# A change to a kernel

A Trainium2 kernel in raw Bass. Each change is traced through the code before it is run; then its result is given, and at the end why.

## The inputs

The reference program's inputs, by name, type and shape:

~~~text
x: float32 [2, 1024, 256]
ctx_512: float32 [2, 64, 128]
g_xattn: float32 [2]
g_ffn: float32 [2]
L0_xattn_ln1_g: float32 [256]
L0_xattn_ln1_b: float32 [256]
L0_xattn_ln2_g: float32 [256]
L0_xattn_ln2_b: float32 [256]
L0_xattn_a1_wq: float32 [16, 256, 32]
L0_xattn_a1_wk: float32 [16, 256, 32]
L0_xattn_a1_wv: float32 [16, 256, 32]
L0_xattn_a1_li1_w: float32 [512, 256]
L0_xattn_a1_li1_b: float32 [256]
L0_xattn_a1_lnx_g: float32 [256]
L0_xattn_a1_lnx_b: float32 [256]
L0_xattn_a1_lny_g: float32 [256]
L0_xattn_a1_lny_b: float32 [256]
L0_xattn_a1_ln3_g: float32 [256]
L0_xattn_a1_ln3_b: float32 [256]
L0_xattn_a1_li2_w: float32 [256, 1024]
L0_xattn_a1_li2_b: float32 [1024]
L0_xattn_a1_li3_w: float32 [1024, 256]
L0_xattn_a1_li3_b: float32 [256]
L0_xattn_a2_wq: float32 [16, 256, 32]
L0_xattn_a2_wk: float32 [16, 128, 32]
L0_xattn_a2_wv: float32 [16, 128, 32]
L0_xattn_a2_li1_w: float32 [512, 256]
L0_xattn_a2_li1_b: float32 [256]
L0_xattn_a2_lnx_g: float32 [256]
L0_xattn_a2_lnx_b: float32 [256]
L0_xattn_a2_lny_g: float32 [128]
L0_xattn_a2_lny_b: float32 [128]
L0_xattn_a2_ln3_g: float32 [256]
L0_xattn_a2_ln3_b: float32 [256]
L0_xattn_a2_li2_w: float32 [256, 1024]
L0_xattn_a2_li2_b: float32 [1024]
L0_xattn_a2_li3_w: float32 [1024, 256]
L0_xattn_a2_li3_b: float32 [256]
L0_ffn_wqkv: float32 [2, 256, 1536]
L0_ffn_q_scale: float32 [2, 64]
L0_ffn_k_scale: float32 [2, 64]
L0_ffn_wo: float32 [2, 512, 256]
L0_ffn_ln_g: float32 [2, 256]
L0_ffn_ln_b: float32 [2, 256]
L0_ffn_w1: float32 [2, 256, 1364]
L0_ffn_b1: float32 [2, 1364]
L0_ffn_w2: float32 [2, 682, 256]
L0_ffn_b2: float32 [2, 256]
L1_xattn_Wq: float32 [256, 256]
L1_xattn_bq: float32 [256]
L1_xattn_Wk: float32 [128, 256]
L1_xattn_bk: float32 [256]
L1_xattn_Wv: float32 [128, 256]
L1_xattn_bv: float32 [256]
L1_xattn_Wo: float32 [256, 256]
L1_xattn_bo: float32 [256]
L1_ffn_norm_weight: float32 [256]
L1_ffn_router_weight: float32 [16, 256]
L1_ffn_router_bias: float32 [16]
L1_ffn_fc1_weight: float32 [16, 1024, 256]
L1_ffn_fc1_bias: float32 [16, 1024]
L1_ffn_fc2_weight: float32 [16, 256, 1024]
L1_ffn_fc2_bias: float32 [16, 256]
~~~

## The kernel

This version passes the check below. Parts that the changes do not touch are left out, as marked.

~~~python
def build(nc, io, out):
    import concourse.bass as bass
    from concourse import mybir
    from collections import namedtuple
    from contextlib import ExitStack
    F32, F16, BF16, U32, I32 = mybir.dt.float32, mybir.dt.float16, mybir.dt.bfloat16, mybir.dt.uint32, mybir.dt.int32
    ALU = mybir.AluOpType
    ACT = mybir.ActivationFunctionType
    X = mybir.AxisListType.X
    P = 128
    B, N, D = io["x"].shape
    TOK = B * N
    NT = TOK // P
    TPB = N // P
    J = 4
    G = NT // J
    GW = J * P
    KD = D // P
    EPS = 1e-5
    def signals(phase, names, last=True):
        sems = []
        for n in names.split():
            sems.append(nc.alloc_semaphore(f"{phase}_{n.lstrip('@')}"))
            if not n.startswith("@"):
                nc.gpsimd.sem_inc(sems[-1], 1)
        if last:
            nc.all_engine_barrier()
        return namedtuple("Signals", names.replace("@", ""))(*sems)
# ... lines 29 to 31 left out
    def sb(name, shape, dt=F32, where=None):
        return (where or stack).enter_context(nc.sbuf_tensor(name, shape, dt))
    def ps(name, shape, where, dt=F32):
        return where.enter_context(nc.psum_tensor(name, shape, dt))
# ... lines 36 to 39 left out
    with stack:
# ... lines 41 to 45 left out
        gate = sb("gate", [P, 4])
        H1, _, D1 = io["L0_xattn_a1_wq"].shape
        HD = H1 * D1
        MC = HD // P
# ... lines 50 to 70 left out
            def ahead(sp, sem, name, width, norm):
                count = dealt_rows(sp, sem, w1, io[name + "li1_w"], width)
                sp.dma_start(w2[:], io[name + "li2_w"].rearrange("(k p) n -> p k n", p=P)).then_inc(sem, 16)
                sp.dma_start(w3[:], io[name + "li3_w"].rearrange("(k p) n -> p k n", p=P)).then_inc(sem, 16)
                sp.dma_start(b1[:], rows(io[name + "li1_b"])).then_inc(sem, 16)
                sp.dma_start(b3[:], rows(io[name + "li3_b"])).then_inc(sem, 16)
                if norm:
                    sp.dma_start(ng[:], rows(io["L0_xattn_ln2_g"])).then_inc(sem, 16)
                    sp.dma_start(nb[:], rows(io["L0_xattn_ln2_b"])).then_inc(sem, 16)
                with nc.allow_non_contiguous_dma(reason="small vectors by channel"):
                    sp.dma_start(b2[:], chan(io[name + "li2_b"])).then_inc(sem, 16)
                    sp.dma_start(aff[:, 0, :], chan(io[name + "ln3_g"])).then_inc(sem, 16)
                    sp.dma_start(aff[:, 1, :], chan(io[name + "ln3_b"])).then_inc(sem, 16)
                return count + (144 if norm else 112)
# ... lines 85 to 87 left out
        CT, CD = io["ctx_512"].shape[1:]
# ... lines 89 to 98 left out
            def ahead(sp, sem):
                sp.dma_start(y[:], io["ctx_512"].rearrange("b t c -> (b t) c")).then_inc(sem, 16)
                sp.dma_start(wk[:], wk_ap).then_inc(sem, 16)
                sp.dma_start(wv[:], wv_ap).then_inc(sem, 16)
                sp.dma_start(wq[:], wq_ap.rearrange("(k p) n -> p k n", p=P)).then_inc(sem, 16)
                with nc.allow_non_contiguous_dma(reason="small vectors by channel"):
                    if x_affine:
                        sp.dma_start(aff[:, 0, :], chan(x_affine[0])).then_inc(sem, 16)
                        sp.dma_start(aff[:, 1, :], chan(x_affine[1])).then_inc(sem, 16)
                        sp.dma_start(yaff[:, 0:1], chan(y_affine[0])).then_inc(sem, 16)
                        sp.dma_start(yaff[:, 1:2], chan(y_affine[1])).then_inc(sem, 16)
                    if biases:
                        sp.dma_start(bq[:], chan(biases[0])).then_inc(sem, 16)
                        sp.dma_start(bk[:], chan(biases[1])).then_inc(sem, 16)
                if biases:
                    sp.dma_start(bv[:], rows(biases[2])).then_inc(sem, 16)
                return 64 + (64 if x_affine else 0) + (48 if biases else 0)
# ... lines 116 to 134 left out
        with ExitStack() as c:
# ... lines 136 to 161 left out
            with nc.Block() as block:
# ... lines 163 to 194 left out
                def _(pool):
# ... lines 196 to 200 left out
                    pool.affine_select(out=ident[:], in_=ident[:], compare_op=ALU.not_equal, fill=1.0,
                                       base=0, pattern=[[-1, P]], channel_multiplier=1).then_inc(s.ident_done, 1)
# ... lines 203 to 299 left out
                def _(act):
# ... lines 301 to 310 left out
                    def affine(g):
# ... lines 312 to 314 left out
                        for k in range(KD):
                            act.activation(xTs[g % 2][:, k, :], zps[k][:], ACT.Identity, bias=aff[:, 1, k:k + 1],
                                           scale=aff[:, 0, k:k + 1]).then_inc(s.affine_done, 1)
                        for k in range(KD):
                            act.activation(yTs[g % 2][:, k, :], zps[k][:], ACT.Identity, bias=aff[:, 3, k:k + 1],
                                           scale=aff[:, 2, k:k + 1]).then_inc(s.affine_done, 1)
                    def high_part(g, n):
# ... lines 322 to 325 left out
                        act.activation(parts[:, t, 0, m, :], pps[n % 6][:], ACT.Copy,
                                       scale=SCALE1 if t == 0 else 1.0).then_inc(s.hi_done, 1)
# ... lines 328 to 353 left out
                def _(pe):
# ... lines 355 to 364 left out
                    def project(g, n):
                        pe.wait_ge(s.affine_done, g * 4 + (2 if n < 4 else 4))
                        last = g * 12 + n - 6
                        if last >= 0:
                            if last % 12 < 8:
                                pe.wait_ge(s.lo_done, last // 12 * 8 + last % 12 + 1)
                            else:
                                pe.wait_ge(s.v_done, last // 12 * 4 + last % 12 - 7)
                        if g == 0 and n % 4 == 0:
                            pe.wait_ge((s.wq_in, s.wk_in, s.wv_in)[n // 4], 16)
                        for k in range(KD):
                            if n < 4:
                                mm = pe.matmul(pps[n % 6][:], wq[:, k, n * P:(n + 1) * P], xTs[g % 2][:, k, :],
                                               start=(k == 0), stop=(k == KD - 1))
                            elif n < 8:
                                mm = pe.matmul(pps[n % 6][:], wk[:, k, (n - 4) * P:(n - 3) * P], yTs[g % 2][:, k, :],
                                               start=(k == 0), stop=(k == KD - 1))
                            else:
                                mm = pe.matmul(pps[n % 6][:], yTs[g % 2][:, k, (n - 8) * P:(n - 7) * P], wv[:, k, :],
                                               start=(k == 0), stop=(k == KD - 1))
                        mm.then_inc(s.proj_done, 1)
# ... lines 386 to 392 left out
        with ExitStack() as c:
# ... lines 394 to 399 left out
            after = sb("after", [P, P], F32, c)
# ... lines 401 to 406 left out
            HB = N // 2
# ... lines 408 to 429 left out
            with nc.Block() as block:
# ... lines 431 to 586 left out
                def _(pool):
                    pool.memset(after[:], 0.0).then_inc(s.cleared, 1)
                    pool.wait_ge(s.cleared, 1)
                    pool.affine_select(out=after[:], in_=after[:], compare_op=ALU.is_ge, fill=1.0,
                                       base=0, pattern=[[1, P]], channel_multiplier=-1).then_inc(s.after_ready, 1)
# ... lines 592 to 603 left out
                        pool.tensor_tensor(blk, blk, after[:], ALU.mult).then_inc(s.masked, 1)
            release(s)
# ... lines 606 to 612 stand in the diff
            NW = HQ * CT
            NP2 = H // 2
            WIDE = 2 * DK
            NC = P // WIDE
# ... lines 617 to 625 stand in the diff
                nmax = sb(phase + "nmax", [P, 2, H], F32, c)
                NPB = 4
                prob = sb(phase + "prob", [P, NPB, H * CT], F32, c)
                pT = sb(phase + "pT", [P, 2, H * CT], F32, c)
                total = sb(phase + "total", [P, 2, H], F32, c)
                rinv = sb(phase + "rinv", [P, 2, H], F32, c)
                sps = [ps(f"{phase}s{i}", [P, H * CT], c) for i in range(2)]
                zps = ps(phase + "z_ps", [P, KD * P], c)
# ... lines 634 to 640 stand in the diff
                QPAIR = sum(1 for n in range(LEAD_Q + 1) if n % J < MC)
                def z_bank(t):
                    return ops[:, 0:KD * P] if t % 2 and t < ZPAIR else zps[:]
                def q_bank(n):
                    return tps[:] if chunk(n) % 2 and chunk(n) < QPAIR else qps[:]
                def live(t):
                    return 0 <= t < NT
                def chunk(n):
                    return n // J * MC + n % J
                def asked(n):
                    return live(n) and n % J < MC
                START = -LEAD_X - 1
                HALF, HH = P // 2, HQ // 2
# ... lines 654 to 657 left out
                def spot(r):
                    m, place = 2 * r // HQ, 2 * r % HQ
                    return (place // HH * MC * HH + m * HH + place % HH) // 2
# ... lines 661 to 667 stand in the diff
                            pool.wait_ge(s.x_moments, t - ready + 1)
                            pool.tensor_scalar(xvar[:, t:t + 1], xmo[:, t, 1:2], EPS, None, ALU.add).then_inc(s.x_var, 1)
                            pool.wait_ge(s.x_var, t - ready + 1)
                            pool.tensor_tensor(xrs[:, t:t + 1], xvar[:, t:t + 1], power[:, 0:1], ALU.pow).then_inc(s.x_rstd, 1)
                        def share(t):
                            pool.wait_ge(s.rinv_done, t + 1)
                            for half in range(2):
# ... lines 675 to 684 stand in the diff
                    def _(dve):
                        def statistics(t):
                            r = t % AHEAD
                            dve.bn_stats(xst[:, r, :], src(t)).then_inc(s.x_stats, 1)
                            dve.wait_ge(s.x_stats, t - ready + 1)
                            dve.bn_aggr(xmo[:, t, :], xst[:, r, :]).then_inc(s.x_moments, 1)
                        def normalise(t):
# ... lines 692 to 695 left out
                            dve.tensor_scalar(z[:, t % 2, :], src(t), xmo[:, t, 0:1], xrs[:, t:t + 1],
                                              ALU.subtract, ALU.mult).then_inc(s.z_done, 1)
                        def heads(buf):
                            return buf.rearrange("p (h t) -> p h t", h=H)
                        def top(t):
# ... lines 701 to 705 left out
                            dve.tensor_tensor(heads(prob[:, t % NPB, :]), heads(sps[t % 2][:]),
                                              nmax[:, t % 2, :].unsqueeze(2).to_broadcast([P, H, CT]),
# ... lines 708 to 725 left out
                    def _(act):
# ... lines 727 to 731 left out
                        def exponent(t):
                            act.wait_ge(s.prob_ready, t + 1)
                            act.activation(prob[:, t % NPB, :], prob[:, t % NPB, :], ACT.Exp, scale=scale).then_inc(s.exp_done, 1)
                        def outputs(t):
                            act.wait_ge(s.pv_done, t + 1)
# ... lines 737 to 742 stand in the diff
                            if g >= 2:
                                act.wait_ge(s.q_done, (g - 1) * MC)
                            act.copy(xT[:, g % 2, :, j * P:(j + 1) * P],
                                     z_bank(t).rearrange("p (k t) -> p k t", k=KD)).then_inc(s.xT_done, 1)
                        def queries(n):
# ... lines 748 to 751 left out
                            if biases:
                                act.activation(qT[:, g % 2, m, :], q_bank(n), ACT.Identity, bias=bq[:, m:m + 1]).then_inc(s.qT_done, 1)
                            else:
                                act.copy(qT[:, g % 2, m, :], q_bank(n)).then_inc(s.qT_done, 1)
                        for it in range(START, NT - 3):
# ... lines 757 to 763 left out
                                inputs(it + LEAD_X)
                            if live(it - 1):
# ... lines 766 to 771 stand in the diff
                        exponent(NT - 2)
                        exponent(NT - 1)
# ... lines 774 to 782 stand in the diff
                        outputs(NT - 1)
                    @block.tensor
                    def _(pe):
                        def turn_probs(t, half):
                            pe.wait_ge(s.shared, 2 * t + half + 1)
                            if t == 0 and half == 0:
                                pe.wait_ge(s.qT_done, QPAIR)
# ... lines 790 to 799 left out
                            for r in range(NP2 // 2):
                                at = (half * NP2 // 2 + r) * P
                                mm = pe.transpose(turned(t, half)[:, r * P:(r + 1) * P], prob[:, t % NPB, at:at + P], ident[:])
                            mm.then_inc(s.p_turned, 1)
                        def turn_z(t):
                            pe.wait_ge(s.z_done, t + 1)
                            if t >= 2:
                                pe.wait_ge(s.xT_done, t - 1 if t <= ZPAIR else t)
# ... lines 808 to 810 left out
                        def project(n):
                            g, m = n // J, n % J
                            pe.wait_ge(s.xT_done, J * g + J)
                            if chunk(n) >= 2:
                                pe.wait_ge(s.qT_done, chunk(n) - 1 if chunk(n) < QPAIR else chunk(n))
                            for k in range(KD):
                                mm = pe.matmul(q_bank(n), wq[:, k, m * P:(m + 1) * P], xT[:, g % 2, k, :],
                                               start=(k == 0), stop=(k == KD - 1))
                            mm.then_inc(s.q_done, 1)
                        def weigh(t):
                            b = t // TPB
                            pe.wait_ge(s.pT_done, 2 * t + 2)
                            if t == 0:
                                pe.wait_ge(s.xT_done, ZPAIR)
                            else:
                                pe.wait_ge(s.out_done, t)
                            for m in range(MC):
                                for a in range(NC):
                                    r = a * MC + m
                                    mm = pe.matmul(ops[a * WIDE:(a + 1) * WIDE, m * P:(m + 1) * P],
# ... lines 831 to 836 stand in the diff
                            if t >= 2:
                                pe.wait_ge(s.prob_ready, t - 1)
                            for m in range(MC):
                                for e in range(2):
                                    at = (e * MC + m) * HH * CT
                                    mm = pe.matmul(sps[t % 2][:, at:at + HH * CT],
# ... lines 843 to 846 left out
                        for it in range(START, NT - 3):
# ... lines 848 to 851 left out
                            if asked(it + LEAD_Q):
                                project(it + LEAD_Q)
                            if live(it - 1):
                                turn_probs(it - 1, 1)
                            if live(it + LEAD_S):
# ... lines 857 to 869 stand in the diff
                        weigh(NT - 1)
# ... lines 871 to 873 left out
        INNER = HL * DL
# ... lines 875 to 878 left out
        wo = ores[:, 3, :].rearrange("p (m n) -> p m n", n=D)
# ... lines 880 to 882 left out
        def attention_ahead(l):
            def load(sp, sem):
# ... lines 885 to 889 left out
                sp.dma_start(wo, io["L0_ffn_wo"][l].rearrange("(m p) n -> p m n", p=P)).then_inc(sem, 16)
                return 96
            return load
        def tails_and_cross(weights, cross):
            w1, w2, w3, b1, b3, ng, nb, b2, aff = weights
# ... lines 895 to 897 left out
            H = H1
# ... lines 899 to 902 left out
            HALF, HH = P // 2, HQ // 2
            AHEAD, NPB = 4, 4
            LEAD_X, LEAD_Q, LEAD_S = 11, 7, 3
            with ExitStack() as c:
# ... lines 907 to 973 left out
                with nc.Block() as block:
# ... lines 975 to 986 left out
                    def _(pool):
                        def base(w, g, j):
                            if g > 0 and j == 0:
                                pool.wait_ge(w.x1_done, g * 2)
                            if w is s2 and g == 0 and j == 0:
                                pool.wait_ge(s2.w_in, W_IN)
                                pool.wait_ge(s1.x1_done, G * 2)
                            pool.tensor_tensor(xb[:, j, :], x0res[:, g * J + j, :], b1[:], ALU.add).then_inc(w.base_done, 1)
# ... lines 995 to 1060 left out
                        def share(t):
# ... lines 1062 to 1066 left out
                        def advance(w, g):
                            first_sums(w, g)
                            if g + 1 < G:
                                bases(w, g + 1)
                            second_sums(w, g)
                            if g + 1 < G:
                                inverse1(w, g + 1)
# ... lines 1074 to 1298 left out
                    def _(act):
                        def normed(w, g):
# ... lines 1301 to 1305 left out
                            for k in range(KD):
                                act.wait_ge(w.z_turned, g * KD + k + 1)
                                act.activation(zT[:, k, :], tps[k], ACT.Identity, bias=aff[:, 1, k:k + 1],
                                               scale=aff[:, 0, k:k + 1]).then_inc(w.zT_done, 1)
# ... lines 1310 to 1501 left out
                        def project(n):
                            g, m = n // J, n % J
                            pe.wait_ge(s.xT_done, J * g + J)
                            if n == 0:
                                pe.wait_ge(s1.x1_done, G * 2)
                            else:
                                pe.wait_ge(s.qT_done, n)
                            for k in range(KD):
                                mm = pe.matmul(qbank[:], wq[:, k, m * P:(m + 1) * P], xT[:, g % 2, k, :],
                                               start=(k == 0), stop=(k == KD - 1))
                            mm.then_inc(s.q_done, 1)
# ... lines 1513 to 1636 left out
            def ahead(sp, sem, l):
                full = (NF - 1) * P
                w1_rows = io["L0_ffn_w1"][l].rearrange("(k p) n -> p k n", p=P)
                for n in range(2):
                    sp.dma_start(w1[:, :, n * full:(n + 1) * full], w1_rows[:, :, n * HID:n * HID + full]).then_inc(sem, 16)
                with nc.allow_non_contiguous_dma(reason="the last channels of values and gates"):
                    for n in range(2):
                        at = 2 * full + n * P // 2
                        sp.dma_start(w1[:, :, at:at + HID - full], w1_rows[:, :, n * HID + full:(n + 1) * HID]).then_inc(sem, 16)
                sp.dma_start(w2[:, 0:NF - 1, :], io["L0_ffn_w2"][l, 0:full, :].rearrange("(k p) n -> p k n", p=P)).then_inc(sem, 16)
                sp.dma_start(w2[0:HID - full, NF - 1, :], io["L0_ffn_w2"][l, full:HID, :]).then_inc(sem, 16)
                sp.dma_start(b2[:], rows(io["L0_ffn_b2"][l])).then_inc(sem, 16)
                with nc.allow_non_contiguous_dma(reason="small vectors by channel"):
                    for n in range(2):
                        sp.dma_start(b1[:, n, 0:NF - 1], chan(io["L0_ffn_b1"][l, n * HID:n * HID + full])).then_inc(sem, 16)
                        sp.dma_start(b1[n * P // 2:n * P // 2 + HID - full, n, NF - 1:NF],
                                     io["L0_ffn_b1"][l, n * HID + full:(n + 1) * HID].unsqueeze(1)).then_inc(sem, 16)
                    sp.dma_start(aff[:, 0, :], chan(io["L0_ffn_ln_g"][l])).then_inc(sem, 16)
                    sp.dma_start(aff[:, 1, :], chan(io["L0_ffn_ln_b"][l])).then_inc(sem, 16)
                return 208
# ... lines 1657 to 1659 left out
        HB = N + 1
# ... lines 1661 to 1663 left out
        def depth_layers(weights, ffn_ahead, x3_weights, x3_ahead, context):
# ... lines 1665 to 1667 left out
            with ExitStack() as c:
# ... lines 1669 to 1733 left out
                with nc.Block() as block:
# ... lines 1735 to 1794 left out
                        def base(w, g):
                            if g > 0:
                                pool.wait_ge(w.x_done, g * 2)
                            for j in range(J):
                                pool.tensor_tensor(xb[:, j, :], x0res[:, g * J + j, :], b2[:], ALU.add).then_inc(w.base_done, 1)
# ... lines 1800 to 2052 left out
                    def _(act):
# ... lines 2054 to 2082 left out
                        def shifted(t):
                            b, at = t // TPB, t % TPB * P
# ... lines 2085 to 2087 left out
                        def normed(w, g):
                            if g > 0:
                                act.wait_ge(w.ag_done, g * NF)
                            for k in range(KD):
                                act.wait_ge(w.z_turned, g * KD + k + 1)
                                act.activation(zT[:, k, :], tps(g)[k][:], ACT.Identity, bias=aff[:, 1, k:k + 1],
                                               scale=aff[:, 0, k:k + 1]).then_inc(w.zT_done, 1)
# ... lines 2095 to 2143 left out
                    def _(pe):
                        def shifted_rows(t, k):
                            at = t // TPB * HB + t % TPB * P
# ... lines 2147 to 2224 left out
                        def project_out(t):
                            pe.wait_ge(s.o_done, t + 1)
                            pe.wait_ge(s.h_done, min(t + LEAD_X + 1, NT))
                            for m in range(INNER // P):
                                mm = pe.matmul(bz[:, 0:D], oT[:, m * P:(m + 1) * P], wo[:, m, :],
                                               start=(m == 0), stop=(m == INNER // P - 1))
                            mm.then_inc(s.wo_done, 1)
# ... lines 2232 to 2277 left out
                        def project(w, g, j):
                            if g > 0 and j % 2 == 0:
                                pe.wait_ge(w.x_done, g * 2 - 1 + j // 2)
                            for f, (f0, n) in enumerate(FCH):
                                if j == 0:
                                    pe.wait_ge(w.h_done, g * NF + f + 1)
                                mm = pe.matmul(p3[j // 2][:, j % 2, :], uT[0:n, f, j * P:(j + 1) * P], w2[0:n, f, :],
                                               start=(f == 0), stop=(f == NF - 1))
                            mm.then_inc(w.p3_done, 1)
                        for l in range(DEPTH):
# ... lines 2288 to 2313 left out
                            for g in range(G):
# ... lines 2315 to 2324 left out
                                for j in range(J):
                                    if g + 1 < G or l + 1 == DEPTH:
                                        project(w, g, j)
# ... lines 2328 to 2331 left out
        D3 = D // H3
        MC3 = D // P
        x3_ctx = ExitStack()
        biases3 = (io["L1_xattn_bq"], io["L1_xattn_bk"], io["L1_xattn_bv"])
        x3_weights, x3_ahead = cross_weights("x3", D, None, None, io["L1_xattn_Wq"], io["L1_xattn_Wk"], io["L1_xattn_Wv"],
                                             biases3, x3_ctx)
        HQ3 = P // D3
        probs = sb("la_pr_x3kblk", [P, HL, 2 * P], F32, x3_ctx)
        vblk3 = sb("x3vblk", [P, B, H3 // 2, 2, D3], F32, x3_ctx)
        x3mo = sb("x3xmo", [P, NT, 2], F32, x3_ctx)
        x3var = sb("x3xvar", [P, NT], F32, x3_ctx)
        x3rs = sb("x3xrs", [P, NT], F32, x3_ctx)
        x3_ready = NT - J
        with ExitStack() as weights_stack:
            ffn, ffn_ahead = ffn_weights(weights_stack)
            depth_layers(ffn, ffn_ahead, x3_weights, x3_ahead, (probs, vblk3, x3mo, x3var, x3rs, x3_ready))
        kblk3 = probs[:].rearrange("p h t -> p (h t)").rearrange("p (b m q t) -> p b m q t", b=B, m=MC3, t=CT)
        r_ctx = ExitStack()
# ... lines 2350 to 2355 stand in the diff
        rw = sb("r_rw", [P, KD, 2, 2 * E], F32, r_ctx)
        rb = sb("r_rb", [P, 1], F32, r_ctx)
        pick = sb("r_pick", [P, 3 * P + E + 1], F32, r_ctx)
        def router_ahead(sp, sem):
            count = dealt_rows(sp, sem, wo, io["L1_xattn_Wo"], 2 * D3)
            sp.dma_start(bo[:], rows(io["L1_xattn_bo"])).then_inc(sem, 16)
            sp.dma_start(nw[:], rows(io["L1_ffn_norm_weight"])).then_inc(sem, 16)
            sp.dma_start(rw[:], io["router_wT"].rearrange("(k p) h n -> p k h n", p=P)).then_inc(sem, 16)
            sp.dma_start(rb[:], io["router_b8"].unsqueeze(1)).then_inc(sem, 16)
# ... lines 2365 to 2371 stand in the diff
        assert CAP == P
        token_rows = nc.dram_tensor("token_rows", (TOK, D), F32).ap()
# ... lines 2374 to 2387 left out
        over = sb("k_over", [P, 2, CAP], F32, moe)
# ... lines 2389 to 2395 stand in the diff
            coef = sb("r_coef", [P, G, J], F32, c)
# ... lines 2397 to 2415 left out
            ahead = sb("k_ahead", [P, 1], F32, c)
# ... lines 2417 to 2423 left out
            tps = [ps(f"r_t{i}", [P, GW], c) for i in range(2)]
            p1 = [ps(f"r_p{i}", [P, 2, D], c) for i in range(4)]
# ... lines 2426 to 2432 stand in the diff
                        "@over_done @counted @placed @summed @room_done @ahead_done @eq_done @first_done @left_done @take_done @mine_done "
                        "@bits_done @rest_done @used_done @laned @moved_done @dealt @idx_done")
            with nc.Block() as block:
                @block.sync
                def _(sp):
                    for r in range(RING):
                        sp.dma_start(w1e[:, r, :, :], io["fc1_T"][r].rearrange("(k p) f -> p k f", p=P)).then_inc(s.next_in, 16)
                        sp.dma_start(w2e[:, r, :, :], io["fc2_T"][r].rearrange("(k p) c -> p k c", p=P)).then_inc(s.next_in, 16)
                    for g in range(G):
# ... lines 2442 to 2448 stand in the diff
                    sp.dma_start(b2e[:].rearrange("p e c -> p (e c)"),
                                 io["L1_ffn_fc2_bias"].rearrange("e c -> (e c)").unsqueeze(0).to_broadcast([P, E * D])).then_inc(s.next_in, 16)
                    sp.wait_ge(s.rows_out, 16 * G)
                    sp.wait_ge(s.base_out, 16)
                    sp.wait_ge(s.next_in, 32 + 32 * RING)
                @block.gpsimd
                def _(pool):
                    def base(g):
                        for j in range(J):
                            pool.tensor_tensor(xres[:, g * J + j, :], xres[:, g * J + j, :], gbo[:], ALU.add).then_inc(s.base_done, 1)
                    def coefficients(g):
                        pool.wait_ge(s.moments, g * J + J)
# ... lines 2461 to 2475 stand in the diff
                        pool.indirect_dma_start(out=xe[:, e, :], out_offset=None, in_=token_rows,
                                                in_offset=bass.IndirectOffsetOnAxis(ap=idxT[:, e:e + 1], axis=0)).then_inc(x_in[e], 16)
# ... lines 2478 to 2491 stand in the diff
                            dve.bn_aggr(mom[:, g, j, :], stat[:, j, :]).then_inc(s.moments, 1)
                        if g >= 2:
                            dve.wait_ge(s.row_done, (g - 1) * J)
                        for j in range(J):
                            dve.wait_ge(s.moments, g * J + j + 1)
                            dve.scalar_tensor_tensor(out=h[:, g % 2, j, :], in0=xres[:, g * J + j, :], scalar=mom[:, g, j, 0:1],
                                                     in1=nw[:], op0=ALU.subtract, op1=ALU.mult).then_inc(s.h_done, 1)
# ... lines 2499 to 2505 left out
                    def share_out(g):
# ... lines 2507 to 2512 left out
                        dve.tensor_tensor(row[:, g, :, D:ROW].rearrange("p (h q) e -> p q h e", h=2),
# ... lines 2514 to 2520 stand in the diff
                    shift(0)
                    advance(3)
# ... lines 2523 to 2547 left out
                    def merge(level, src, n):
                        dve.tensor_copy(back[0:n, :], src[n:2 * n, ::-1]).then_inc(s.reversed, 1)
                        dve.wait_ge(s.reversed, level + 1)
                        dve.tensor_tensor(mrg[0][0:n, :], src[0:n, :], back[0:n, :], ALU.max).then_inc(s.merged, 1)
# ... lines 2552 to 2615 left out
                    H = CAP // 2
                    dve.scalar_tensor_tensor(out=lane[0][:, H:], in0=place[:], scalar=pick[:, 3 * P + E:3 * P + E + 1], in1=used[:],
                                             op0=ALU.add, op1=ALU.mult).then_inc(s.laned, 1)
                    for n in range(7):
# ... lines 2620 to 2625 left out
                        dve.tensor_tensor(moved[:], a[:, H - sh:H - sh + CAP], a[:, H:], ALU.subtract).then_inc(s.moved_done, 1)
# ... lines 2627 to 2636 left out
                def _(act):
                    def rows_ready(g):
                        act.wait_ge(s.coef_done, g + 1)
                        for j in range(J):
                            act.wait_ge(s.h_done, g * J + j + 1)
                            act.activation(row[:, g, j, 0:D], h[:, g % 2, j, :], ACT.Copy,
                                           scale=coef[:, g, j:j + 1]).then_inc(s.row_done, 1)
                    def turned_rows(g):
                        if g >= 2:
                            act.wait_ge(s.lgT_done, g - 1)
                        for k in range(KD):
                            act.wait_ge(s.row_turned, g * KD + k + 1)
                            act.copy(xT[:, g % 2, k, :], tps[k][:]).then_inc(s.xT_done, 1)
# ... lines 2650 to 2663 left out
                            turned_rows(g + 1)
                        exponent(g)
# ... lines 2666 to 2673 stand in the diff
                            for k in range(KD):
                                mm = pe.matmul(p1[g % 2 * 2 + j // 2][:, j % 2, :], ores[:, t // TPB * MC3 + k, at:at + P], wo[:, k, :],
                                               start=(k == 0), stop=(k == KD - 1))
                            mm.then_inc(s.p1_done, 1)
                    def turn_rows(g):
                        pe.wait_ge(s.row_done, g * J + J)
                        if g > 0:
                            pe.wait_ge(s.xT_done, g * KD)
# ... lines 2682 to 2685 left out
                    def route(g):
                        pe.wait_ge(s.xT_done, g * KD + KD)
# ... lines 2688 to 2694 left out
                    def turn_logits(g):
                        pe.wait_ge(s.lgT_out, g + 1)
                        if g > 0:
                            pe.wait_ge(s.shifted, g)
                        q = slice(32 * g, 32 * g + 32)
# ... lines 2700 to 2718 stand in the diff
                    pe.wait_ge(s.shifted, G)
# ... lines 2720 to 2722 left out
        with ExitStack() as c:
# ... lines 2724 to 2741 left out
            bx = [ps(f"bx{i}", [P, D], c) for i in range(2)]
            bh = [ps(f"bh{i}", [P, FC, P], c) for i in range(2)]
            by = [ps(f"by{i}", [P, D], c) for i in range(2)]
            p_in = [nc.alloc_semaphore(f"e_p_in{i}") for i in range(E)]
            s = signals("e", "@w_in0 @w_in1 @w_in2 @w_in3 @turned @xT_done @fc1_done @gelu_done "
# ... lines 2747 to 2910 left out
def shape_constants(tokens=1024, dim=64, window=128):
# ... lines 2912 to 2916 left out
    base = ((half + np.float32(0.4 * dim)) / np.float32(1.4 * dim)).astype(np.float32)
    power = (t - tokens // 2) / np.float32(window // 2)
    scale = (base[None, :] ** power[:, None]).astype(np.float32)
# ... lines 2920 to 2930 left out
    before = same & (seg[:, None] < seg[None, :])
# ... lines 2932 to 2935 left out
def kernel(**inputs):
# ... lines 2937 to 2957 left out
    for name, a in given.items():
        arrays["in_" + name] = a
        io[name] = nc.dram_tensor("in_" + name, a.shape, mybir.dt.from_np(a.dtype), kind="ExternalInput").ap()
# ... lines 2961 to 2963 left out
~~~

## The check

Each version is built for the chip and then run in the instruction-level simulator with its race detector on. The run must end, and the outputs must be finite and agree with the reference within bounds. A version can fail by a data race, a semaphore race, a deadlock, NaN or inf, wrong values, a read of memory that it has not written, or a refusal by the build. The simulator fills memory that was never written with NaN and refuses most reads of bytes that still belong to an earlier tile.

## Change 1, to the kernel above

~~~diff
--- before.py
+++ after.py
@@ -606,7 +606,7 @@
         release(landed)
         qkctx.close()
         vctx.close()
-        def cross_attention(phase, H, DK, src, res, weights, context, biases, scale, ahead):
+        def cross_attention(phase, H, DK, src, res, weights, context, following, biases, scale, ahead):
             W = H * DK
             MC = W // P
             HQ = P // DK
@@ -617,9 +617,11 @@
             LEAD_X, LEAD_Q, LEAD_S = 9, 5, 3
             _, wq, _, _, _, _, bq, _, _ = weights
             kblk, vblk, xmo, xvar, xrs, ready = context
+            wo, bo, gbo, carried, loads = following
             with ExitStack() as c:
                 AHEAD = 4
                 xst = sb(phase + "xst", [P, AHEAD, 6], F32, c)
+                share_of = sb(phase + "share", [P, 2, D], F32, c)
                 z = sb(phase + "z", [P, 2, D], F32, c)
                 xT = sb(phase + "xT", [P, 2, KD, GW], F32, c)
                 qT = sb(phase + "qT", [P, 2, MC, GW], F32, c)
@@ -634,7 +636,7 @@
                 qps = ps(phase + "q_ps", [P, GW], c)
                 ops = ps(phase + "o_ps", [P, 512], c)
                 tps = ps(phase + "t_ps", [P, 512], c)
-                s = signals(phase, "@next_in @x_stats @x_moments @x_var "
+                s = signals(phase, "@next_in @gbo_done @base_done @w_done @w_out @advanced @x_stats @x_moments @x_var "
                             "@x_rstd @z_done @z_turned @xT_done @q_done @qT_done @scores @max_done @prob_ready @exp_done "
                             "@p_turned @pT_done @pv_done @totalled @rinv_done @shared @out_done")
                 ZPAIR = LEAD_X - 1
@@ -661,7 +663,8 @@
                 with nc.Block() as block:
                     @block.sync
                     def _(sp):
-                        sp.wait_ge(s.next_in, ahead(sp, s.next_in))
+                        assert ahead(sp, s.next_in) == loads
+                        sp.wait_ge(s.next_in, loads)
                     @block.gpsimd
                     def _(pool):
                         def inverse_deviation(t):
@@ -675,10 +678,24 @@
                                 part = prob[:, t % NPB, half * 512:(half + 1) * 512].rearrange("p (h t) -> p h t", h=H // 2)
                                 pool.tensor_tensor(part, part, rinv[:, t % 2, half * H // 2:(half + 1) * H // 2].unsqueeze(2)
                                                    .to_broadcast([P, H // 2, CT]), ALU.mult).then_inc(s.shared, 1)
+                        def base(t):
+                            pool.wait_ge(s.z_done, t + 1)
+                            pool.tensor_tensor(src(t), src(t), gbo[:], ALU.add).then_inc(s.base_done, 1)
+                        def advance(t):
+                            pool.wait_ge(s.base_done, t + 1)
+                            pool.wait_ge(s.w_out, t + 1)
+                            pool.tensor_tensor(src(t), src(t), share_of[:, t % 2, :], ALU.add).then_inc(s.advanced, 1)
+                        pool.wait_ge(s.next_in, loads)
+                        pool.tensor_scalar(gbo[:], bo[:], gate[:, 1:2], None, ALU.mult).then_inc(s.gbo_done, 1)
+                        pool.wait_ge(s.gbo_done, 1)
+                        for t in range(carried):
+                            base(t)
                         for t in range(ready, LEAD_X + AHEAD):
                             inverse_deviation(t)
                         for t in range(NT):
                             share(t)
+                            if 8 <= t < 8 + carried:
+                                advance(t - 8)
                             if live(t + LEAD_X + AHEAD):
                                 inverse_deviation(t + LEAD_X + AHEAD)
                     @block.vector
@@ -737,6 +754,12 @@
                             at = t % TPB * P
                             act.copy(res[:, t // TPB * MC:(t // TPB + 1) * MC, at:at + P],
                                      ops[:, 0:MC * P].rearrange("p (m t) -> p m t", m=MC)).then_inc(s.out_done, 1)
+                        def output_share(t):
+                            act.wait_ge(s.w_done, t + 1)
+                            if t >= 2:
+                                act.wait_ge(s.advanced, t - 1)
+                            act.activation(share_of[:, t % 2, :], (qps if t % 2 else zps)[:, 0:D], ACT.Copy,
+                                           scale=gate[:, 1:2]).then_inc(s.w_out, 1)
                         def inputs(t):
                             g, j = t // J, t % J
                             act.wait_ge(s.z_turned, t + 1)
@@ -766,6 +789,8 @@
                                 evacuate(it - 1, 1)
                             if asked(it + LEAD_Q):
                                 queries(it + LEAD_Q)
+                            if 7 <= it < 13:
+                                output_share(it - 7)
                         evacuate(NT - 4, 0)
                         outputs(NT - 5)
                         evacuate(NT - 4, 1)
@@ -774,9 +799,11 @@
                         evacuate(NT - 3, 0)
                         outputs(NT - 4)
                         evacuate(NT - 3, 1)
+                        output_share(6)
                         evacuate(NT - 2, 0)
                         outputs(NT - 3)
                         evacuate(NT - 2, 1)
+                        output_share(7)
                         evacuate(NT - 1, 0)
                         outputs(NT - 2)
                         evacuate(NT - 1, 1)
@@ -831,6 +858,20 @@
                                                    vblk[:, b, r, :, :].rearrange("p q d -> p (q d)"),
                                                    pT[:, t % 2, spot(r) * P:(spot(r) + 1) * P], start=True, stop=True)
                             mm.then_inc(s.pv_done, 1)
+                        def project_out(t):
+                            if t == 0:
+                                pe.wait_ge(s.xT_done, NT)
+                                pe.wait_ge(s.next_in, loads)
+                            if t == 1:
+                                pe.wait_ge(s.qT_done, G * MC)
+                            pe.wait_ge(s.out_done, t + 1)
+                            if t >= 2:
+                                pe.wait_ge(s.w_out, t - 1)
+                            at = t % TPB * P
+                            for k in range(MC):
+                                mm = pe.matmul((qps if t % 2 else zps)[:, 0:D], res[:, t // TPB * MC + k, at:at + P], wo[:, k, :],
+                                               start=(k == 0), stop=(k == MC - 1))
+                            mm.then_inc(s.w_done, 1)
                         def score(t):
                             b, g, j = t // TPB, t // J, t % J
                             pe.wait_ge(s.qT_done, MC * (g + 1))
@@ -857,13 +898,17 @@
                                 score(it + LEAD_S)
                             if live(it - 1):
                                 weigh(it - 1)
+                            if 7 <= it < 13:
+                                project_out(it - 7)
                         for t in (NT - 4, NT - 3):
                             turn_probs(t, 0)
                             turn_probs(t, 1)
                         weigh(NT - 4)
                         weigh(NT - 3)
+                        project_out(6)
                         turn_probs(NT - 2, 0)
                         turn_probs(NT - 2, 1)
+                        project_out(7)
                         turn_probs(NT - 1, 0)
                         weigh(NT - 2)
                         turn_probs(NT - 1, 1)
@@ -2350,6 +2395,10 @@
         E = io["L1_ffn_router_bias"].shape[0]
         wo = sb("r_wo", [P, KD, D], F32, r_ctx)
         bo = sb("r_bo", [P, D], F32, r_ctx)
+        gbo = sb("r_gbo", [P, D], F32, r_ctx)
+        CARRIED = 8
+        FIRST = CARRIED // J
+        ROUTER_LOADS = 16 * (P // (2 * D3)) + 80
         nw = sb("r_nw", [P, D], F32, r_ctx)
         SEG = P // E
         SEGW = TOK // SEG
@@ -2365,7 +2414,7 @@
             sp.dma_start(pick[:], io["pick"]).then_inc(sem, 16)
             return count + 80
         cross_attention("x3", H3, D3, lambda t: xres[:, t, :], ores, x3_weights,
-                        (kblk3, vblk3, x3mo, x3var, x3rs, x3_ready), biases3, D3 ** -0.5, router_ahead)
+                        (kblk3, vblk3, x3mo, x3var, x3rs, x3_ready), (wo, bo, gbo, CARRIED, ROUTER_LOADS), biases3, D3 ** -0.5, router_ahead)
         FE = io["L1_ffn_fc1_bias"].shape[1]
         CAP = max(1, -(-TOK // E))
         ROW = D + E
@@ -2389,7 +2438,6 @@
         used = sb("k_used", [P, CAP], F32, moe)
         least = sb("k_least", [P, 1], F32, moe)
         with ExitStack() as c:
-            gbo = sb("r_gbo", [P, D], F32, c)
             stat = sb("r_stat", [P, J, 6], F32, c)
             mom = sb("r_mom", [P, G, J, 2], F32, c)
             var = sb("r_var", [P, G, J], F32, c)
@@ -2426,7 +2474,7 @@
             plg = ps("r_lgps", [P, J, E], c)
             plt = ps("r_ltps", [P, SEGW], c)
             sums = p1[0][:, 0, 0:3]
-            s = signals("r", "@zeroed @base_out @gbo_done @base_done @p1_done @x_done @stats @moments @var_done "
+            s = signals("r", "@zeroed @base_out @base_done @p1_done @x_done @stats @moments @var_done "
                         "@coef_done @h_done @row_done @row_turned @xT_done @lgT_done @lgT_out @lg_turned "
                         "@top_done @shifted @exp_done @den_done @rden_done @probs_done @rows_out "
                         "@next_in @best_done @found @removed @reversed @merged @sorted @in_blocks @met @low_done @low_turned @least0 @spread "
@@ -2442,7 +2490,7 @@
                         sp.wait_ge(s.row_done, g * J + J)
                         sp.dma_start(token_rows.rearrange("(t p) c -> p t c", p=P)[:, g * J:(g + 1) * J, :],
                                      row[:, g, :, 0:D]).then_inc(s.rows_out, 16)
-                    sp.wait_ge(s.x_done, G * J)
+                    sp.wait_ge(s.x_done, G * J - CARRIED)
                     sp.dma_start(out.rearrange("b (t p) c -> p (b t) c", p=P), xres[:]).then_inc(s.base_out, 16)
                     with nc.allow_non_contiguous_dma(reason="biases by channel"):
                         sp.dma_start(b1e[:], io["L1_ffn_fc1_bias"].rearrange("e (k p) -> p e k", p=P)).then_inc(s.next_in, 16)
@@ -2461,15 +2509,12 @@
                         pool.tensor_scalar(var[:, g, :], mom[:, g, :, 1], 1.0 + EPS, EPS * EPS, ALU.mult, ALU.add).then_inc(s.var_done, 1)
                         pool.wait_ge(s.var_done, g + 1)
                         pool.tensor_tensor(coef[:, g, :], var[:, g, :], power[:, 0:J], ALU.pow).then_inc(s.coef_done, 1)
-                    pool.wait_ge(s.gbo_done, 1)
-                    base(0)
+                    base(FIRST)
                     for i in range(2):
                         pool.memset(lane[i][:, 0:CAP // 2], 0.0).then_inc(s.zeroed, 1)
-                    base(1)
+                    base(FIRST + 1)
                     for g in range(G):
                         coefficients(g)
-                        if g + 2 < G:
-                            base(g + 2)
                     pool.wait_ge(s.idx_done, 1)
                     pool.wait_ge(s.rows_out, 16 * G)
                     for e in range(2):
@@ -2478,14 +2523,15 @@
                 @block.vector
                 def _(dve):
                     def advance(g):
-                        for j in range(J):
+                        for j in range(J if g >= FIRST else 0):
                             t = g * J + j
-                            dve.wait_ge(s.p1_done, g * J + j // 2 * 2 + 2)
-                            dve.wait_ge(s.base_done, t + 1)
+                            dve.wait_ge(s.p1_done, t // 2 * 2 + 2 - CARRIED)
+                            dve.wait_ge(s.base_done, t + 1 - CARRIED)
                             dve.scalar_tensor_tensor(out=xres[:, t, :], in0=p1[g % 2 * 2 + j // 2][:, j % 2, :], scalar=gate[:, 1:2],
                                                      in1=xres[:, t, :], op0=ALU.mult, op1=ALU.add).then_inc(s.x_done, 1)
                         for j in range(J):
-                            dve.wait_ge(s.x_done, g * J + j + 1)
+                            if g >= FIRST:
+                                dve.wait_ge(s.x_done, g * J + j + 1 - CARRIED)
                             dve.bn_stats(stat[:, j, :], xres[:, g * J + j, :]).then_inc(s.stats, 1)
                         for j in range(J):
                             dve.wait_ge(s.stats, g * J + j + 1)
@@ -2514,7 +2560,6 @@
                                           ex[:].rearrange("p (q h) e -> p q h e", h=2),
                                           rden[:].rearrange("p (q h) -> p q h", h=2).unsqueeze(3).to_broadcast([P, 2, 2, E]),
                                           ALU.mult).then_inc(s.probs_done, 1)
-                    dve.tensor_scalar(gbo[:], bo[:], gate[:, 1:2], None, ALU.mult).then_inc(s.gbo_done, 1)
                     advance(0)
                     advance(1)
                     advance(2)
@@ -2666,8 +2711,6 @@
                 @block.tensor
                 def _(pe):
                     def project(g):
-                        if g >= 2:
-                            pe.wait_ge(s.x_done, (g - 1) * J)
                         for j in range(J):
                             t = g * J + j
                             at = t % TPB * P
@@ -2700,19 +2743,16 @@
                         for j in range(SEGW // P):
                             mm = pe.transpose(plg[:, 2 * j:2 * j + 2, :], logits[q, j * P:(j + 1) * P], ident[q, q])
                         mm.then_inc(s.lg_turned, 1)
-                    project(0)
-                    project(1)
-                    project(2)
+                    project(FIRST)
+                    project(FIRST + 1)
                     turn_rows(0)
                     for g in range(G):
                         route(g)
-                        if g == 0:
-                            project(3)
                         if g + 1 < G:
                             turn_rows(g + 1)
                         turn_logits(g)
                     pe.wait_ge(s.counted, 1)
-                    pe.wait_ge(s.x_done, G * J)
+                    pe.wait_ge(s.x_done, G * J - CARRIED)
                     pe.matmul(p1[0][:, 0, 0:2], pick[:, 0:P], cnt[:], start=True, stop=True)
                     pe.matmul(p1[0][:, 0, 2:3], pick[:, P:2 * P], cnt[:, 0:1], start=True, stop=True).then_inc(s.summed, 1)
                     pe.wait_ge(s.laned, 8)
~~~

### Trace

1. The hunks in order.
   - `cross_attention` gains `following`, unpacked as `wo, bo, gbo, carried, loads`. New SBUF tile `share_of` [P,2,D].
   - Signals gain `gbo_done base_done w_done w_out advanced`.
   - SP asserts the load count equals `loads`.
   - Pool: `gbo`, `base(t)` on `xres` tiles 0..7, and `advance(t)` after `share(t+8)`.
   - ACT: `output_share` reads zps/qps and writes `share_of`.
   - PE: `project_out` writes zps (t even) or qps (t odd).
   - `gbo` moves to `r_ctx`; CARRIED=8, FIRST=2, ROUTER_LOADS are set.
   - Router phase: tiles 0..7 lose their base, projection and advance. The waits on `x_done`, `p1_done` and `base_done` drop by 8, and `gbo_done` goes.

2. Shapes. The old code ran `project(0)` to `project(3)`, so G=4 and NT=16. Halves of 512 columns and `vblk3` with 2·CT=P give CT=64, H=16, DK=16. `MC` equals KD because W=D. `ores` and `wo` are indexed exactly as in the router's own matmul. KD·P=D, so `zps[:,0:D]` fits, and `qps` is 512 wide.

3. Does the assert hold? `ROUTER_LOADS` is 16·(128//32)+80 = 144. The five printed loads (bo, nw, rw, rb, pick) are the 80. The rest is `dealt_rows`' count, whose body is left out; four dealt pieces of width 32 would agree with 64. No printed line contradicts it.

4. Who writes `bo`, `wo`, `gbo` and `gate` before first use? Pool does `pool.wait_ge(s.next_in, loads)`, writes `gbo`, then waits `gbo_done`. PE waits `next_in` at t==0. The Trainium skill says only the full DMA count proves landing; `loads` is the total of all transfers on that semaphore, so neither wait passes early. `gate` comes from an earlier phase and is not rewritten here.

5. Does `base(t)` overwrite `xres` tile t before its readers finish? Readers are `normalise(t)` and, from `ready`=12 on, `statistics`. `base` covers 0..7 and waits `z_done` t+1. `normalise` increments `z_done` once per tile in order. The write follows the read.

6. Can Pool stall on `base(7)` before `inverse_deviation(12)`? It needs z_done=8. Normalise of tiles 0..7 uses moments made before this phase, since `ready`=12, and buffer recycling goes through `turn_z` and `inputs`, which run nine iterations ahead of the same tile's share. With LEAD_X=9, tile 7 is turned at it=-2, while PE first turns probabilities later. No edge leads back to Pool.

7. PSUM zps. `project_out(0)`, at it=7, waits `xT_done` 16. `inputs(it+9)` reaches tile 15 at it=6, so that is met and every earlier ACT read of zps has ended. For t=2, PE waits w_out≥1, which is `output_share(0)`, the reader of that bank. For t=6 it waits 5, the count after `output_share(4)`. Same-bank PE writes and ACT reads are ordered each time.

8. PSUM qps. `project_out(1)`, at it=8, waits `qT_done` G·MC=8. The last asked query is n=13, issued at it+5=13, i.e. it=8, on both PE and ACT before the new calls. So the wait can be met and qps is idle. For t=3, w_out≥2 covers `output_share(1)`. Could `turned(t, half)` also use qps late? Its definition and lines 790 to 799 are left out; the printed `QPAIR` wait ties its opening use to tps. Nothing printed puts it in qps.

9. `share_of` slots. `output_share(2)` writes slot 0 after advanced≥1, i.e. `advance(0)`, its previous reader. `output_share(7)` waits advanced≥6, so `advance(5)` has finished. Pool's read waits w_out t+1. Both directions hold.

10. Deadlock, middle trip it=9 (t=2). PE `project_out(2)` comes after `weigh(8)`, which needs evacuations and `outputs(7)` that ACT does earlier in it=9, before `output_share(2)`. ACT then wants advanced≥1: Pool's `advance(0)` follows `share(8)`, which PE's `turn_probs(8)` already needed, and waits w_out≥1, done at it=7. The score waits at it=9 ask `prob_ready` for tile 10. The tail begins with exponent(14), so the loop's last trip, it=12, covers exponent(13), pointing to exponent(it+1) in ACT's trip `it`, before the new call. No cycle.

11. Tail. `range(START, 13)` ends at it=12, so shares 0..5 are in the loop.
    - PE does weigh(13), `project_out(6)` (w_out≥5), the turns of tile 14, `project_out(7)` (w_out≥6).
    - ACT does `evacuate(13,1)`, `output_share(6)` (advanced≥5, `advance(4)` after share 12), and later `output_share(7)`.
    - Pool's `share(14)` follows `advance(5)`, w_out≥6, met at it=12. `share(15)` follows `advance(6)`, w_out≥7, from `output_share(6)`, which ACT reaches before anything from tile 15. `advance(7)` is after `share(15)` and needs w_out 8, for which PE needs only tile 14's turns.
    All counts are reached.

12. Operand legality. Pool touches only SBUF: xres, bo, gbo, share_of, gate. ACT reads PSUM with a per-partition SBUF scale. PE writes 256 fp32 columns inside one bank, starting and ending its own group; the first matmul has start=True, and no other open group shares that bank given steps 7 and 8.

13. Router phase, DVE. `advance(0)` and `advance(1)` skip the update and go to `bn_stats` on tiles 0..7, last written by Pool in the previous block. Does anything order them? `signals` for the "r" phase ends in `nc.all_engine_barrier()`, after the preceding block has closed. For g=2, j=0: t=8, p1_done≥10-8=2, base_done≥1, x_done≥1. For the last, t=15: p1_done≥8, base_done≥8, x_done≥8. PE projects tiles 8..15 for 8 increments and Pool's bases give 8.

14. Removed waits. PE's `x_done` wait guarded p1 reuse; now g=2 uses p1[0..1] and g=3 uses p1[2..3], once each. The later `sums` write to p1[0] waits x_done≥8, all DVE reads. `stat` reuse between groups is covered by the retained `moments` waits before h. The output DMA waits x_done 8, which means tiles 8..15 are final; 0..7 were final at the barrier. Pool issues both bases before `coefficients`, without waiting on others, so DVE's `advance(2)` is not starved.

15. Values and space. Each carried tile gets x + gate·bo + gate·(ores·wo), the same sum in another association. The new SBUF is 2 KiB in x3, plus a 1 KiB tile living longer; a total cannot be formed.

16. Weighing. The riskiest new access is `project_out` into qps and zps, recycled from the query and transpose streams; `pe.wait_ge(s.qT_done, G * MC)`, `pe.wait_ge(s.xT_done, NT)` and `pe.wait_ge(s.w_out, t - 1)` close it. What stays open is the unseen bank choice in `turned` and the unseen count in `dealt_rows`. The forecast is a pass.

Verdict before the run: it passes the check (chance of passing: 80 in 100).

### Result

The version passed the check.

## Why change 1 passed

A near version failed with a data race:

~~~text
PsumBankConflict: PSUM bank conflict (core 0): Activation READ(x3z_ps) and the earlier PE WRITE(x3z_ps) both use PSUM bank 4, partitions 0-31, and nothing orders them: the earlier instruction is PE instruction #6756 and engine Activation is only synchronized with PE instructions through #6746.
Prior Instruction I-20445 :  PE Matmult out=[dt.float32@x3z_ps_set+256:[[512, 128], [1, 256]]] in=[dt.float32@r_wo_set+256:[[512, 128], [1, 256]], dt.float32@ores_set+1920:[[8192, 128], [1, 128]]] start_tensor_calc=False stop_tensor_calc=True tile_size=(128, 128) tile_position=(0, 0)  update:S[x3_w_done]++1
[cut]
~~~

From that version to this one:

~~~diff
--- before.py
+++ after.py
@@ -633,5 +633,5 @@
                 rinv = sb(phase + "rinv", [P, 2, H], F32, c)
                 sps = [ps(f"{phase}s{i}", [P, H * CT], c) for i in range(2)]
-                zps = ps(phase + "z_ps", [P, 512], c)
+                zps = ps(phase + "z_ps", [P, KD * P], c)
                 qps = ps(phase + "q_ps", [P, GW], c)
                 ops = ps(phase + "o_ps", [P, 512], c)
@@ -643,5 +643,5 @@
                 QPAIR = sum(1 for n in range(LEAD_Q + 1) if n % J < MC)
                 def z_bank(t):
-                    return ops[:, 0:KD * P] if t % 2 and t < ZPAIR else zps[:, 0:KD * P]
+                    return ops[:, 0:KD * P] if t % 2 and t < ZPAIR else zps[:]
                 def q_bank(n):
                     return tps[:] if chunk(n) % 2 and chunk(n) < QPAIR else qps[:]
@@ -759,5 +759,5 @@
                             if t >= 2:
                                 act.wait_ge(s.advanced, t - 1)
-                            act.activation(share_of[:, t % 2, :], zps[:, t % 2 * D:(t % 2 + 1) * D], ACT.Copy,
+                            act.activation(share_of[:, t % 2, :], (qps if t % 2 else zps)[:, 0:D], ACT.Copy,
                                            scale=gate[:, 1:2]).then_inc(s.w_out, 1)
                         def inputs(t):
@@ -863,4 +863,6 @@
                                 pe.wait_ge(s.xT_done, NT)
                                 pe.wait_ge(s.next_in, loads)
+                            if t == 1:
+                                pe.wait_ge(s.qT_done, G * MC)
                             pe.wait_ge(s.out_done, t + 1)
                             if t >= 2:
@@ -868,5 +870,5 @@
                             at = t % TPB * P
                             for k in range(MC):
-                                mm = pe.matmul(zps[:, t % 2 * D:(t % 2 + 1) * D], res[:, t // TPB * MC + k, at:at + P], wo[:, k, :],
+                                mm = pe.matmul((qps if t % 2 else zps)[:, 0:D], res[:, t // TPB * MC + k, at:at + P], wo[:, k, :],
                                                start=(k == 0), stop=(k == MC - 1))
                             mm.then_inc(s.w_done, 1)
~~~

The change could most easily have broken at the PSUM hand-over between `project_out` on PE and `output_share` on ACT. Of those reads, `project_out(t)` itself waits only for tile t-2, by `pe.wait_ge(s.w_out, t - 1)`. Up to t = 6 the `weigh` just before it also waits `out_done` for an `outputs` call that ACT appears to make after `output_share(t - 1)`. Before `project_out(7)` only the turns of tile 14 stand, so there PE may write tile 7 while ACT still reads tile 6.

That is safe because consecutive tiles use different banks: `(qps if t % 2 else zps)[:, 0:D]`, in both the matmul and the activation. `pe.wait_ge(s.qT_done, G * MC)` at t == 1 keeps the first output product off `qps` until the last query has been evacuated.

The near version kept both parities in `zps`, as column halves `t % 2 * D`. Its message names a PE write at offset 256 of `x3z_ps`, the odd half, and an ACT read of the same bank 4 that does not wait for it; the read is likely of the even half, one tile earlier. Disjoint columns did not help.

The deciding rule comes from the message and agrees with the Trainium skill's PSUM page: two engines on one bank and quadrant must be ordered, whatever the columns. The simulator pass settles nothing about the chip.

The trace in hindsight. The forecast was right, and steps 7 and 8 decided it: the zps and qps waits, with w_out≥1 for t=2 and 5 for t=6, and `qT_done` 8 met at it=8. Three details are false, and none changes the verdict. In step 10 the ACT tail begins with `evacuate(NT - 4, 0)`; `exponent(14)` is only its first exponent. In step 11 ACT does run `exponent(NT - 1)`, which is of tile 15, before `output_share(6)`, but that call does not need `share(15)`. In step 15 the association is not another one: both versions add gate·(ores·wo) to x + gate·bo.

Step 8 left the bank choice in `turned` open, step 3 the count from `dealt_rows`, and step 10 inferred `exponent(it+1)` from left-out lines. The pass settles the assert at 144 and shows neither a conflict on qps nor a deadlock in this run. The trace never says outright that PE may write tile 7 while ACT reads tile 6, which is why the alternating banks matter.

To carry over. When a double-buffered PE result waits only for the read two tiles back, check that the two slots are separate PSUM banks and not column halves of one, and that each borrowed bank's earlier user has been waited out.
